# A change to a kernel

A Trainium2 kernel in raw Bass. Each change is traced through the code before it is run; then its result is given, and at the end why.

## The inputs

The reference program's inputs, by name, type and shape:

~~~text
L0_attn_x: float32 [2, 512, 256]
L0_attn_Wq: float32 [3, 256, 256]
L0_attn_Wk: float32 [3, 256, 256]
L0_attn_Wv: float32 [3, 256, 256]
L0_attn_fc_w: float32 [256, 256]
L0_attn_fc_b: float32 [256]
L0_ffn_W_up: float32 [1024, 256]
L0_ffn_W_gate: float32 [1024, 256]
L0_ffn_W_down: float32 [256, 1024]
L1_attn_W_Q: float32 [16, 256, 128]
L1_attn_W_K: float32 [16, 256, 128]
L1_attn_W_V: float32 [16, 256, 128]
L1_attn_W_O: float32 [16, 128, 256]
L1_attn_b_Q: float32 [16, 128]
L1_attn_b_K: float32 [16, 128]
L1_attn_b_V: float32 [16, 128]
L1_attn_b_O: float32 [256]
L1_ffn_weight: float32 [256, 256]
L1_ffn_bias: float32 [256]
~~~

## The kernel

This version passes the check below. Parts that the changes do not touch are left out, as marked.

~~~python
from contextlib import ExitStack
import concourse.bass as bass
from concourse import mybir
F32 = mybir.dt.float32
F32R = mybir.dt.float32r
BF16 = mybir.dt.bfloat16
ALU = mybir.AluOpType
ACT = mybir.ActivationFunctionType
AX = mybir.AxisListType
RADD = bass.bass_isa.ReduceOp.add
P = 128
D = 256
KD = D // P
HALVES = 2
SEQ = 512
CT = SEQ // P
TILES = HALVES * CT
EPS = 1e-5
H0 = 3
DE = 1024
ECH = DE // P
FFN_STEPS = HALVES * ECH
H1 = 16
DH = 128
PAIRS = H1 // 2
WINDOWS = 2 * H1
QSCALE = float(1.0 / (DH ** 0.5))
MASKED = -1e30
W_COLS = KD * 2 * DH
PACK = 4 * W_COLS + 6
QMAX = 127.0
QMIN = -128.0
ROUND = 1.5 * 2.0 ** 23
def build(nc, x, wq0, wk0, wv0, fcT, fcb, wupT, wgateT, wdownT, pack1, bo1, qw, qb, out):
    ctx = ExitStack()
    with ctx:
        def sb(name, shape, dt=F32, where=ctx):
            return where.enter_context(nc.sbuf_tensor(name, shape, dt))
        def sem(name):
            return ctx.enter_context(nc.semaphore(name))
        X = sb("X", [P, TILES, D])
        XN = sb("XN", [P, CT, D])
# ... lines 43 to 68 left out
        tnhalf = sb("tnhalf", [P, 3])
        gdscale = sb("gdscale", [P, 1])
        stage = sb("stage", [P, PACK])
        W_hi = sb("W_hi", [P, 3, KD, 2 * DH], F32R)
# ... lines 73 to 103 left out
        SIL = sb("SIL", [P, 3, SEQ])
        HID = sb("HID", [P, 3, SEQ])
# ... lines 106 to 110 left out
        K_lo = sb("K_lo", [P, 2, SEQ], F32R)
        V_hi = sb("V_hi", [P, TILES, 2 * DH], F32R)
        V_lo = sb("V_lo", [P, TILES, 2 * DH], F32R)
        PR = sb("PR", [P, CT, SEQ])
        PT_hi = sb("PT_hi", [P, CT, SEQ], F32R)
        PT_lo = sb("PT_lo", [P, CT, SEQ], F32R)
        Z_hi = sb("Z_hi", [P, 2, SEQ], F32R)
# ... lines 118 to 126 left out
        XQ_b = sb("XQ_b", [P, TILES, D], BF16)
        XQT = sb("XQT", [P, TILES, KD, P], BF16)
        OUT = sb("OUT", [P, TILES, D])
        bank = [ctx.enter_context(nc.psum_tensor(f"bank{i}", [P, 512], F32)) for i in range(8)]
        ld_x = [sem(f"ld_x{b}") for b in range(HALVES)]
        ld_qk0 = [sem(f"ld_qk0_{h}") for h in range(H0)]
        ld_v0, ld_bias, ld_qw = sem("ld_v0"), sem("ld_bias"), sem("ld_qw")
        ld_w = [sem(f"ld_w{i}") for i in range(3)]
        ld_pack = sem("ld_pack")
        st_out = sem("st_out")
        table_set = sem("table_set")
        pool_step, consts, masks = sem("pool_step"), sem("consts"), sem("masks")
        ln_stats, ln_aggr, ln_var = sem("ln_stats"), sem("ln_aggr"), sem("ln_var")
        ln_rstd, ln_norm = sem("ln_rstd"), sem("ln_norm")
        xt_psum, xt_hi, xt_lo = sem("xt_psum"), sem("xt_hi"), sem("xt_lo")
        x_biased, x_added = sem("x_biased"), sem("x_added")
        qw_step, qw_diag = sem("qw_step"), sem("qw_diag")
        qw_psum, qw_done = sem("qw_psum"), sem("qw_done")
        pj0_psum, pj0_hi, pj0_done = sem("pj0_psum"), sem("pj0_hi"), sem("pj0_done")
        s0_psum, s0_max, s0_exp = sem("s0_psum"), sem("s0_max"), sem("s0_exp")
        e0_hi, e0_lo, r0 = sem("e0_hi"), sem("e0_lo"), sem("r0")
        o0_psum = sem("o0_psum")
        t_abs, t_sum, t_step, t_neg, t_ready = (sem(n) for n in ("t_abs", "t_sum", "t_step", "t_neg", "t_ready"))
        up_psum, gate_psum, silu_done, prod_done = (sem(n) for n in ("up_psum", "gate_psum", "silu_done", "prod_done"))
        hid_hi, hid_lo, down_done = sem("hid_hi"), sem("hid_lo"), sem("down_done")
        wa_hi, wa_dve, wa_pool = sem("wa_hi"), sem("wa_dve"), sem("wa_pool")
        wb_dve, wb_pool, bv_ready = sem("wb_dve"), sem("wb_pool"), sem("bv_ready")
        pj_psum, pj_hi, pj_lo = sem("pj_psum"), sem("pj_hi"), sem("pj_lo")
        s_psum, s_max, s_exp, s_rec, p_norm = (sem(n) for n in ("s_psum", "s_max", "s_exp", "s_rec", "p_norm"))
        t_psum, pt_hi, t_free = sem("t_psum"), sem("pt_hi"), sem("t_free")
        z_psum, z_hi, z_free = sem("z_psum"), sem("z_hi"), sem("z_free")
        o_psum, o_free = sem("o_psum"), sem("o_free")
        q_absmax, q_scale, q_inv, q_clip, q_round = (
            sem(n) for n in ("q_absmax", "q_scale", "q_inv", "q_clip", "q_round"))
        q_ready, qt_psum, qt_done, y_psum = (sem(n) for n in ("q_ready", "qt_psum", "qt_done", "y_psum"))
        y_scaled, y_weighted = sem("y_scaled"), sem("y_weighted")
        y_product = sem("y_product")
        y_out, y_done = sem("y_out"), sem("y_done")
        block = ctx.enter_context(nc.Block())
        def steps(text):
            return [(step[0], int(step[1])) for step in text.split()]
        EVEN_PE = steps("T0 T1 O0 S0 T2 T3 S1 Q0 S2 O1 A0 K1 S3 V2")
        EVEN_ACT = steps("T0 T1 W2 O0 S0 T2 T3 S1 Q0 S2 O1 A0 K1 S3")
        EVEN_DVE = steps("T0 T1 S0 W2 O0 T2 T3 S1 Q0 S2 O1 A0 K1 S3")
        ODD_PE = steps("T0 T1 S0 Q0 T2 T3 S1 S2 K1 A0 S3 V2")
        ODD_ACT = steps("T0 T1 W2 S0 Q0 T2 T3 S1 S2 K1 A0 S3")
        ODD_DVE = steps("T0 T1 S0 W2 Q0 T2 T3 S1 S2 K1 A0 S3")
        ORDERS = {"pe": (EVEN_PE, ODD_PE), "act": (EVEN_ACT, ODD_ACT), "dve": (EVEN_DVE, ODD_DVE)}
        def window_work(engine, ww, first=False, last=False):
            order = ORDERS[engine][ww % 2]
            if last and ww == 2:
                order = [step for step in order if step[0] != "A"] + (steps("A0") if engine == "pe" else [])
            if last and ww == 3 and engine != "pe":
                order = steps("T0 T1 T2 T3 B0 A0")
            for kind, c in order:
                if first and kind == "O":
                    continue
                if last and ((ww >= 2 and kind in "QKV") or (ww == 3 and kind in "SW")):
                    continue
                yield kind, c
        LN_BANKS = {0: (0, 1), 1: (6, 7), 2: (0, 1), 3: (0, 1), 4: (0, 1), 5: (6, 7)}
        GF_USES = 2 * H0
        def y_use(s, j):
            return GF_USES + (j if s == 0 else 2 + 6 * (s - 1) + CT + j)
        def v_use(s, m):
            return GF_USES + 2 + 6 * s + m
        def pj0_bank(use):
            return bank[3 + use % 3]
        def q_bank(t):
            return bank[3 * (t % 2)][:].bitcast(BF16)
        GROUPS = ((0, CT), (CT, CT + 2), (CT + 2, TILES))
        POOL_TILE = CT - 1
        def z_bank(w):
            return bank[1 if isinstance(w, int) and w == WINDOWS - 1 else 6]
        def out_bank(last, r):
            return bank[5 if last and r == 1 else 7]
        def split_mm(pe, dst, a_hi, a_lo, b_hi, b_lo, first, last, share=False):
            pe.matmul(dst, a_hi, b_hi, start=first, stop=False, skip_group_check=share)
            pe.matmul(dst, a_hi, b_lo, start=False, stop=False, skip_group_check=share)
            return pe.matmul(dst, a_lo, b_hi, start=False, stop=last, skip_group_check=share)
        def half_cols(b, c=0, n=CT):
            return slice(b * SEQ + c * P, b * SEQ + (c + n) * P)
        @block.sync
        def _(sp):
            for h in range(H0):
                sp.dma_start(Wk_sb[:, KD * h:KD * (h + 1), :],
                             wk0[h].rearrange("(k p) e -> p k e", p=P)).then_inc(ld_qk0[h], 16)
                if h == 0:
                    sp.dma_start(X[:, 0:CT, :], x[0].rearrange("(c p) d -> p c d", p=P)).then_inc(ld_x[0], 16)
            sp.dma_start(Wv_sb[:], wv0.rearrange("h (k p) e -> p (h k) e", p=P)).then_inc(ld_v0, 16)
            sp.dma_start(fcT_sb[:], fcT.rearrange("(k p) o -> p k o", p=P)).then_inc(ld_v0, 16)
            sp.dma_start(X[:, CT:TILES, :], x[1].rearrange("(c p) d -> p c d", p=P)).then_inc(ld_x[1], 16)
            for i, w in enumerate((wupT, wgateT)):
                sp.dma_start(wraw[:, i, :].rearrange("p (k e) -> p k e", k=KD),
                             w.rearrange("(k p) e -> p k e", p=P)).then_inc(ld_w[i], 16)
            sp.dma_start(wraw[:, 2, :].rearrange("p (k d) -> p k d", k=ECH),
                         wdownT.rearrange("(k p) d -> p k d", p=P)).then_inc(ld_w[2], 16)
            sp.dma_start(stage[:], pack1[0]).then_inc(ld_pack, 16)
            with sp.Fori(1, PAIRS) as p:
# ... lines 226 to 228 left out
            stores = ((y_done, POOL_TILE, 0, POOL_TILE), (y_done, POOL_TILE + 2, *GROUPS[1]),
                      (y_out, 1, POOL_TILE, CT), (y_done, POOL_TILE + 4, *GROUPS[2]))
            for ready, count, t0, t1 in stores:
                sp.wait_ge(ready, count)
                rows = slice(t0 % CT * P, (t0 % CT + t1 - t0) * P)
                sp.dma_start(out[t0 // CT, rows, :].rearrange("(c p) d -> p c d", p=P),
                             OUT[:, t0:t1, :]).then_inc(st_out, 16)
            sp.wait_ge(st_out, 16 * len(stores))
        @block.tensor
        def _(pe):
            def layernorm_turn(k):
                b = k % 2
                b0, b1 = LN_BANKS[k]
                for c in range(CT):
                    pe.wait_ge(ln_norm, CT * k + c + 1)
                    for j, bk in enumerate((b0, b1)):
                        mm = pe.transpose(bank[bk][:, c * P:(c + 1) * P], XN[:, c, j * P:(j + 1) * P], ident[:])
                mm.then_inc(xt_psum, 1)
            pe.wait_ge(consts, 1)
            for g in range(GF_USES):
                h = g % H0
                pe.wait_ge(*((ld_qk0[h], 32) if g < H0 else (ld_v0, 32)))
                if g == 2:
                    layernorm_turn(0)
# ... lines 253 to 255 left out
                for e in range(KD):
                    for d in range(KD):
                        if g < H0:
                            lhs, rhs = Wq_sb[:, KD * h + d, e * P:(e + 1) * P], Wk_sb[:, KD * h + d, :]
                        else:
                            lhs, rhs = Wv_sb[:, KD * h + d, e * P:(e + 1) * P], fcT_sb[:, d, :]
                        mm = pe.matmul(dst[:, e * D:(e + 1) * D], lhs, rhs, start=(d == 0), stop=(d == KD - 1))
                mm.then_inc(pj0_psum, 1)
            def int8_weights():
                pe.wait_ge(qw_diag, 1)
                for j in range(KD):
                    mm = pe.matmul(bank[6][:, j * P:(j + 1) * P], ones[:], diag[:, j, :], start=True, stop=True)
                mm.then_inc(qw_psum, 1)
                pe.wait_ge(qw_diag, 2)
                turned = bank[7][:].bitcast(BF16)
                for o in range(KD):
                    for d in range(KD):
                        mm = pe.transpose(turned[:, d * D + o * P:d * D + (o + 1) * P],
                                          wq_b[:, o, d * P:(d + 1) * P], ident_b[:])
                mm.then_inc(qw_psum, 1)
            def project_y(s):
                b, h = divmod(s, H0)
                pe.wait_ge(xt_lo, 2 * (b + 1))
                for j in range(KD):
                    use = y_use(s, j)
                    pe.wait_ge(pj0_done, use - 2)
                    for k in range(KD):
                        mm = split_mm(pe, pj0_bank(use)[:], GF_hi[:, h, k, j * P:(j + 1) * P],
                                      GF_lo[:, h, k, j * P:(j + 1) * P], XT_hi[:, k, half_cols(b)],
                                      XT_lo[:, k, half_cols(b)], k == 0, k == KD - 1)
                    mm.then_inc(pj0_psum, 1)
            def scores0(s, m):
                b, h = divmod(s, H0)
                i = CT * s + m
                if i >= 3:
                    pe.wait_ge(s0_exp, i - 2)
                for k in range(KD):
                    mm = split_mm(pe, bank[i % 3][:], XT_hi[:, k, half_cols(b, m, 1)], XT_lo[:, k, half_cols(b, m, 1)],
                                  Y_hi[:, k, :], Y_lo[:, k, :], k == 0, k == KD - 1)
                mm.then_inc(s0_psum, 1)
            def values0(s, m):
                b, h = divmod(s, H0)
                use = v_use(s, m)
                pe.wait_ge(pj0_done, use - 2)
                for k in range(KD):
                    mm = split_mm(pe, pj0_bank(use)[:, 0:D], XT_hi[:, k, half_cols(b, m, 1)],
                                  XT_lo[:, k, half_cols(b, m, 1)], GF_hi[:, H0 + h, k, :], GF_lo[:, H0 + h, k, :],
                                  k == 0, k == KD - 1)
                mm.then_inc(pj0_psum, 1)
            def attend0(s):
                b, h = divmod(s, H0)
                if s == 0:
                    pe.wait_ge(xt_lo, 4)
                elif h == 0:
                    pe.wait_ge(qw_done, 2)
                for m in range(CT):
# ... lines 312 to 322 left out
            for s in range(steps0):
# ... lines 324 to 334 left out
                if s == H0:
                    pe.wait_ge(x_added, CT)
                    int8_weights()
                if s + 1 < steps0:
                    project_y(s + 1)
                else:
                    pe.wait_ge(s0_exp, CT * steps0)
                    layernorm_turn(2)
# ... lines 343 to 357 left out
            def down(q):
                b, e = divmod(q, ECH)
                pe.wait_ge(hid_lo, q + 1)
                if e == 0:
                    pe.wait_ge(x_added, CT * (HALVES + b))
                for c in range(CT):
                    dst = bank[6 + c // 2][:, (c % 2) * D:(c % 2 + 1) * D]
                    pe.matmul(dst, HID_hi[:, q % 3, c * P:(c + 1) * P], T_down[:, e, :],
                              start=(e == 0 and c % 2 == 0), stop=False, skip_group_check=True)
                    mm = pe.matmul(dst, HID_lo[:, q % 3, c * P:(c + 1) * P], T_down[:, e, :],
                                   start=False, stop=(e == ECH - 1), skip_group_check=True)
                mm.then_inc(down_done, 1)
# ... lines 370 to 378 left out
            def project_qk(w, ww, which):
                b, h = divmod(ww % 4, 2)
                use3 = 3 * ww + which
                first_pair = isinstance(w, int) and w < 2
                if not (first_pair and use3 < 2):
                    pe.wait_ge(pj_lo, 3 * w + which - 1)
                for k in range(KD):
                    cols = slice(h * DH, (h + 1) * DH)
                    mm = split_mm(pe, bank[use3 % 2][:], W_hi[:, which, k, cols], W_lo[:, which, k, cols],
                                  XT_hi[:, k, half_cols(b)], XT_lo[:, k, half_cols(b)], k == 0, k == KD - 1)
                mm.then_inc(pj_psum, 1)
            def project_v(w, ww):
                b, part = divmod(ww % 4, 2)
                use3 = 3 * ww + 2
                pe.wait_ge(pj_lo, 3 * w + 1)
                for i in range(2):
                    c = 2 * part + i
                    for k in range(KD):
                        mm = split_mm(pe, bank[use3 % 2][:, i * 2 * DH:(i + 1) * 2 * DH],
                                      XT_hi[:, k, half_cols(b, c, 1)], XT_lo[:, k, half_cols(b, c, 1)],
                                      W_hi[:, 2, k, :], W_lo[:, 2, k, :], k == 0, k == KD - 1)
                mm.then_inc(pj_psum, 1)
            def scores(w, ww, c):
# ... lines 402 to 410 left out
                m0 = max(c - 1, 0) * P
                pe.matmul(dst[:, m0:m0 + 2 * P], ident_r[:], causal[:, P:3 * P] if c == 0 else causal[:, 0:2 * P],
                          start=False, stop=False, skip_group_check=True)
                pe.matmul(dst[:, 0:n], Q_hi[:, slot, cols], K_lo[:, slot, 0:n], start=False, stop=False)
                pe.matmul(dst[:, 0:n], Q_lo[:, slot, cols], K_hi[:, slot, 0:n], start=False,
                          stop=True).then_inc(s_psum, 1)
            def turn(w, c):
                pe.wait_ge(p_norm, 4 * w + c + 1)
                pe.wait_ge(t_free, 4 * w + c + 1)
                for j in range(c + 1):
                    mm = pe.transpose(bank[4 + c % 2][:, j * P:(j + 1) * P], PR[:, c, j * P:(j + 1) * P], ident[:])
                mm.then_inc(t_psum, 1)
            def attend(w, ww, p):
# ... lines 424 to 429 left out
                for j in range(CT):
                    q0 = min(j * P, SEQ - 2 * P)
                    v = (slice(None), CT * b + j, slice(h * DH, (h + 1) * DH))
                    mm = split_mm(pe, z_bank(w)[:, q0:SEQ], V_hi[v], V_lo[v], PT_hi[:, j, q0:SEQ], PT_lo[:, j, q0:SEQ],
                                  j == 0, j == CT - 1, share=True)
                mm.then_inc(z_psum, 1)
# ... lines 436 to 448 left out
            def window(p, ww, first=False, last=False):
                w = 4 * p + ww
                for kind, c in window_work("pe", ww, first, last):
                    if kind == "T":
                        turn(w, c)
                    elif kind == "S":
                        scores(w + 1, ww + 1, c)
                    elif kind == "A":
                        attend(w, ww % 4, p + ww // 4)
                    elif kind == "V":
                        if ww == 2:
                            pe.wait_ge(wa_pool, 2 * p + 4)
                        project_v(w + 2, ww + 2)
                    elif kind == "O":
                        project_out(p, 0 if ww == 2 else 1, c)
                    elif kind in "QK":
                        if ww == 2:
                            pe.wait_ge(wa_dve, 2 * p + 3 + c)
# ... lines 467 to 472 left out
            def int8_linear(g):
# ... lines 474 to 480 left out
                for t in range(*GROUPS[g]):
                    pe.wait_ge(qt_done, t + 1)
                    if t >= 2:
                        pe.wait_ge(*((y_scaled, t - 1) if t - 2 < CT else (y_product, t - 1 - CT)))
                    for k in range(KD):
                        mm = pe.matmul(bank[1 + t % 2][:, 0:D], XQT[:, t, k, :], wqT[:, k, :],
# ... lines 487 to 515 left out
        def _(act):
# ... lines 517 to 522 left out
            def layernorm_hi(k):
                b = k % 2
                act.wait_ge(xt_psum, k + 1)
                for j, bk in enumerate(LN_BANKS[k]):
                    act.copy(XT_hi[:, j, half_cols(b)], bank[bk][:]).then_inc(xt_hi, 1)
            for g in range(GF_USES):
                act.wait_ge(pj0_psum, g + 1)
                act.mul(GF_hi[:, g, :, :].rearrange("p k e -> p (k e)"), pj0_bank(g)[:],
                        1.0 / D ** 0.5 if g < H0 else 1.0 / H0).then_inc(pj0_hi, 1)
                if g == 1:
                    layernorm_hi(0)
            def y_hi(s):
                for j in range(KD):
                    use = y_use(s, j)
                    act.wait_ge(pj0_psum, use + 1)
                    act.copy(Y_hi[:, j, :], pj0_bank(use)[:]).then_inc(pj0_hi, 1)
            y_hi(0)
            for s in range(HALVES * H0):
                def exp0(m):
                    i = CT * s + m
                    act.wait_ge(s0_max, i + 1)
                    if s > 0:
                        act.wait_ge(e0_lo, CT * (s - 1) + m + 1)
                    act.activation(E0[:, m, :], bank[i % 3][:], ACT.Exp, bias=nmax0[:, m:m + 1], scale=1.0,
                                   accum_out=sum0[:, m:m + 1]).then_inc(s0_exp, 1)
                def v_hi(m):
                    use = v_use(s, m)
                    act.wait_ge(pj0_psum, use + 1)
                    act.wait_ge(r0, CT * s + m + 1)
                    act.activation(V0_hi[:, m, :], pj0_bank(use)[:, 0:D], ACT.Copy,
                                   scale=rec0[:, m:m + 1]).then_inc(pj0_hi, 1)
# ... lines 554 to 564 left out
            def silu(q):
                act.wait_ge(up_psum, q + 1)
                if q >= 3:
                    act.wait_ge(prod_done, q - 2)
                act.activation(SIL[:, q % 3, :], bank[2 + q % 2][:], ACT.Silu, scale=tscale[:, 0:1]).then_inc(silu_done, 1)
            def hidden_hi(q):
                act.wait_ge(prod_done, q + 1)
                if q >= 3:
                    act.wait_ge(down_done, q - 2)
                act.copy(HID_hi[:, q % 3, :], HID[:, q % 3, :]).then_inc(hid_hi, 1)
# ... lines 575 to 589 left out
            def project_hi(w, ww, which):
                b, h = divmod(ww % 4, 2)
                use3 = 3 * ww + which
                act.wait_ge(pj_psum, 3 * w + which + 1)
                src = bank[use3 % 2][:]
                if which == 2:
                    t0 = CT * b + 2 * h
                    ins = act.copy(V_hi[:, t0:t0 + 2, :].rearrange("p t e -> p (t e)"), src)
                else:
                    dst = (Q_hi, K_hi)[which][:, ww % 2, :]
                    ins = act.activation(dst, src, ACT.Identity, bias=bqk[:, 2 * which + h:2 * which + h + 1], scale=1.0)
                ins.then_inc(pj_hi, 1)
            def exp1(w, c):
                act.wait_ge(s_max, 4 * w + c + 1)
                act.activation(PR[:, c, 0:(c + 1) * P], bank[2 + c % 2][:, 0:(c + 1) * P], ACT.Exp,
                               bias=nmax1[:, c:c + 1], scale=1.0, accum_out=sum1[:, c:c + 1]).then_inc(s_exp, 1)
            def probs_hi(w, c):
                act.wait_ge(t_psum, 4 * w + c + 1)
                act.copy(PT_hi[:, 0:c + 1, c * P:(c + 1) * P],
                         bank[4 + c % 2][:, 0:(c + 1) * P].rearrange("p (j q) -> p j q", q=P)).then_inc(pt_hi, 1)
            def z_high(w, h):
                act.wait_ge(z_psum, w + 1)
                act.activation(Z_hi[:, h, :], z_bank(w)[:], ACT.Identity, bias=bv[:, h:h + 1], scale=1.0).then_inc(z_hi, 1)
# ... lines 613 to 621 left out
            def window(p, ww, first=False, last=False):
                w = 4 * p + ww
                for kind, c in window_work("act", ww, first, last):
                    if kind == "T":
                        probs_hi(w, c)
                    elif kind == "S":
                        exp1(w + 1, c)
                    elif kind == "A":
                        if ww % 4 == 0:
                            act.wait_ge(bv_ready, p + ww // 4 + 1)
                        z_high(w, ww % 2)
                    elif kind == "B":
                        z_high(w - 1, 0)
                    elif kind in "QK":
                        if ww == 2:
                            act.wait_ge(wa_dve, 2 * p + 3 + c)
                        project_hi(w + 2, ww + 2, c)
                    elif kind == "W":
                        if first:
                            layernorm_hi(5)
                        project_hi(w + 1, ww + 1, c)
            def quantised(g):
                act.wait_ge(q_round, g + 1)
                for t in range(*GROUPS[g]):
                    act.activation(XQ_b[:, t, :], XQ2[:, t % CT, :], ACT.Copy, bias=-ROUND, scale=1.0).then_inc(q_ready, 1)
            def int8_turned(g):
                for t in range(*GROUPS[g]):
                    act.wait_ge(qt_psum, t + 1)
                    act.copy(XQT[:, t, :, :].rearrange("p k n -> p (k n)"), q_bank(t)[:, 0:D]).then_inc(qt_done, 1)
            def scale_tokens():
                act.wait_ge(q_scale, 1)
                for t in range(CT):
                    act.wait_ge(y_psum, t + 1)
                    act.activation(OUT[:, t, :], bank[1 + t % 2][:, 0:D], ACT.Copy,
                                   scale=xs[:, t:t + 1]).then_inc(y_scaled, 1)
# ... lines 657 to 668 left out
        def _(pool):
# ... lines 670 to 682 left out
            def rstd(k, c0=0, c1=CT):
                pool.wait_ge(ln_var, k + 1 + (c0 > 0))
                pool.tensor_tensor(ln_rs[:, c0:c1], ln_ve[:, c0:c1], neg_half[:, c0:c1], ALU.pow).then_inc(ln_rstd, 1)
            def add_bias(k, bias, c0=0, c1=CT):
                b = k % 2
                pool.wait_ge(ln_norm, CT * k + c1)
                for c in range(c0, c1):
                    t = CT * b + c
                    pool.tensor_tensor(X[:, t, :], X[:, t, :], bias[:], ALU.add).then_inc(x_biased, 1)
            rstd(0)
            pool.wait_ge(ld_bias, 48)
# ... lines 694 to 696 left out
            for s in range(HALVES * H0):
                for m in range(CT):
                    pool.wait_ge(e0_hi, CT * s + m + 1)
                    pool.tensor_tensor(E0_lo[:, m, :], E0[:, m, :], E0_hi[:, m, :], ALU.subtract).then_inc(e0_lo, 1)
                    if s == H0 + 1 and m == 1:
                        rstd(2)
# ... lines 703 to 705 left out
            def split_a(p, i):
                pool.wait_ge(wa_hi, 3 * p + i + 1)
                pool.tensor_tensor(W_lo[:, i, :, :].rearrange("p k e -> p (k e)"),
                                   stage[:, i * W_COLS:(i + 1) * W_COLS],
                                   W_hi[:, i, :, :].rearrange("p k e -> p (k e)"), ALU.subtract).then_inc(wa_pool, 1)
            def split_b(p):
                pool.wait_ge(wb_dve, p + 1)
                pool.tensor_tensor(WO_lo[:].rearrange("p h o -> p (h o)"), stage[:, 3 * W_COLS:4 * W_COLS],
                                   WO_hi[:].rearrange("p h o -> p (h o)"), ALU.subtract).then_inc(wb_pool, 1)
            for q in range(FFN_STEPS):
                pool.wait_ge(hid_hi, q + 1)
                if q >= 3:
                    pool.wait_ge(down_done, q - 2)
                pool.tensor_tensor(HID_lo[:, q % 3, :], HID[:, q % 3, :], HID_hi[:, q % 3, :],
                                   ALU.subtract).then_inc(hid_lo, 1)
                if q == 1:
                    rstd(3)
# ... lines 723 to 728 left out
            def normalise(w, part):
                pool.wait_ge(s_rec, 2 * w + part + 1)
                if part == 0:
                    pool.tensor_tensor(PR[:, 0, 0:P], PR[:, 0, 0:P], rec1[:, 0:1].to_broadcast([P, P]),
                                       ALU.mult).then_inc(p_norm, 1)
                    for c in range(1, CT - 1):
                        pool.tensor_scalar(PR[:, c, 0:(c + 1) * P], PR[:, c, 0:(c + 1) * P], rec1[:, c:c + 1], 1.0,
                                           ALU.mult, ALU.mult).then_inc(p_norm, 1)
                else:
                    pool.tensor_tensor(PR[:, CT - 1, 0:P], PR[:, CT - 1, 0:P],
                                       rec1[:, CT - 1:CT].to_broadcast([P, P]), ALU.mult)
# ... lines 740 to 777 left out
        def _(dve):
            def ln_statistics(k, c0=0, c1=CT):
                b = k % 2
                for c in range(c0, c1):
                    dve.bn_stats(ln_st[:, c, :], X[:, CT * b + c, :]).then_inc(ln_stats, 1)
            def ln_variance(k, c0=0, c1=CT):
                dve.wait_ge(ln_stats, CT * k + c1)
                for c in range(c0, c1):
                    dve.bn_aggr(ln_mv[:, c, :], ln_st[:, c, :]).then_inc(ln_aggr, 1)
                dve.wait_ge(ln_aggr, CT * k + c1)
                dve.tensor_scalar(ln_ve[:, c0:c1], ln_mv[:, c0:c1, 1], EPS, None, ALU.add).then_inc(ln_var, 1)
            def ln_normalise(k, c0=0, c1=CT, part=0):
                b = k % 2
                dve.wait_ge(ln_rstd, k + 1 + part)
                for c in range(c0, c1):
                    dve.tensor_scalar(XN[:, c, :], X[:, CT * b + c, :], ln_mv[:, c, 0:1], ln_rs[:, c:c + 1],
                                      ALU.subtract, ALU.mult).then_inc(ln_norm, 1)
            def layernorm(k):
                ln_statistics(k)
                ln_variance(k)
                ln_normalise(k)
            def layernorm_lo(k, signals=(xt_lo, xt_lo)):
                b = k % 2
                for j, bk in enumerate(LN_BANKS[k]):
                    dve.wait_ge(xt_hi, 2 * k + j + 1)
                    dve.tensor_tensor(XT_lo[:, j, half_cols(b)], bank[bk][:], XT_hi[:, j, half_cols(b)],
                                      ALU.subtract).then_inc(signals[j], 1)
            dve.wait_ge(ld_x[0], 16)
            layernorm(0)
            def int8_weights(step):
                if step == 0:
                    dve.wait_ge(ld_qw, 16)
                    dve.tensor_reduce(qam[:], qw_sb[:], AX.X, ALU.max, apply_absolute_value=True).then_inc(qw_step, 1)
                elif step == 1:
                    dve.wait_ge(qw_step, 1)
                    dve.tensor_scalar(qws[:], qam[:], 1e-8, 1.0 / QMAX, ALU.max, ALU.mult).then_inc(qw_step, 1)
                    dve.wait_ge(qw_step, 2)
                    dve.reciprocal(qinv[:], qws[:]).then_inc(qw_step, 1)
                    for k in range(KD):
                        last = dve.tensor_scalar(diag[:, k, :], ident[:], qws[:, k:k + 1], None, ALU.mult)
                    last.then_inc(qw_diag, 1)
                elif step == 2:
                    dve.wait_ge(qw_step, 3)
                    for k in range(KD):
                        dve.tensor_scalar(qw_sb[:, k, :], qw_sb[:, k, :], qinv[:, k:k + 1], QMAX, ALU.mult,
                                          ALU.min).then_inc(qw_step, 1)
                elif step == 3:
                    dve.wait_ge(qw_step, 5)
                    dve.tensor_scalar(qw_sb[:], qw_sb[:], QMIN, ROUND, ALU.max, ALU.add).then_inc(qw_step, 1)
                    dve.wait_ge(qw_step, 6)
                    dve.tensor_scalar(wq_b[:], qw_sb[:], ROUND, None, ALU.subtract).then_inc(qw_diag, 1)
                else:
                    dve.wait_ge(qw_psum, 1)
                    dve.tensor_copy(ws_bc[:], bank[6][:, 0:D]).then_inc(qw_done, 1)
                    dve.wait_ge(qw_psum, 2)
                    dve.tensor_copy(wqT[:].rearrange("p k o -> p (k o)"),
                                    bank[7][:].bitcast(BF16)[:, 0:KD * D]).then_inc(qw_done, 1)
            dve.wait_ge(consts, 1)
            for g in range(GF_USES):
                dve.wait_ge(pj0_hi, g + 1)
                dve.scalar_tensor_tensor(GF_lo[:, g, :, :].rearrange("p k e -> p (k e)"), pj0_bank(g)[:],
                                         1.0 / D ** 0.5 if g < H0 else 1.0 / H0,
                                         GF_hi[:, g, :, :].rearrange("p k e -> p (k e)"),
                                         ALU.mult, ALU.subtract).then_inc(pj0_done, 1)
                if g == 1:
                    layernorm_lo(0)
# ... lines 844 to 851 left out
            def y_low(s):
                for j in range(KD):
                    use = y_use(s, j)
                    acts[0] += 1
                    dve.wait_ge(pj0_hi, acts[0])
                    dve.tensor_tensor(Y_lo[:, j, :], pj0_bank(use)[:], Y_hi[:, j, :],
                                      ALU.subtract).then_inc(pj0_done, 1)
            def max0(s, m):
                i = CT * s + m
                dve.wait_ge(s0_psum, i + 1)
                dve.tensor_reduce(nmax0[:, m:m + 1], bank[i % 3][:], AX.X, ALU.max, negate=True).then_inc(s0_max, 1)
            def after_exp0(s, m):
                i = CT * s + m
                dve.wait_ge(s0_exp, i + 1)
                dve.reciprocal(rec0[:, m:m + 1], sum0[:, m:m + 1]).then_inc(r0, 1)
                dve.tensor_copy(E0_hi[:, m, :], E0[:, m, :]).then_inc(e0_hi, 1)
            def v_low(s, m):
                use = v_use(s, m)
                acts[0] += 1
                dve.wait_ge(pj0_hi, acts[0])
                dve.scalar_tensor_tensor(V0_lo[:, m, :], pj0_bank(use)[:, 0:D], rec0[:, m:m + 1], V0_hi[:, m, :],
                                         ALU.mult, ALU.subtract).then_inc(pj0_done, 1)
            def ternary_abs(i):
                dve.wait_ge(ld_w[i], 16)
                dve.tensor_reduce(w_abs[:, i:i + 1], wraw[:, i, :], AX.X, ALU.add,
                                  apply_absolute_value=True).then_inc(t_abs, 1)
            def ternary_scales():
                dve.wait_ge(t_sum, 1)
                dve.tensor_scalar(tscale[:], w_sum[:], 1.0 / (DE * D), 1e-8, ALU.mult, ALU.add).then_inc(t_step, 1)
                dve.wait_ge(t_step, 1)
                dve.tensor_scalar(thalf[:], tscale[:], 0.5, None, ALU.mult)
                dve.tensor_scalar(tnhalf[:], tscale[:], -0.5, None, ALU.mult)
                dve.tensor_scalar(gdscale[:], tscale[:, 1:2], tscale[:, 2:3], None, ALU.mult).then_inc(t_step, 1)
            def ternary(i, dst):
                dve.wait_ge(t_step, 2)
                if i > 0:
                    dve.wait_ge(t_ready, i)
                dve.tensor_scalar(tneg[:], wraw[:, i, :], tnhalf[:, i:i + 1], None, ALU.is_lt).then_inc(t_neg, 1)
                dve.wait_ge(t_neg, i + 1)
                dve.scalar_tensor_tensor(dst, wraw[:, i, :], thalf[:, i:i + 1], tneg[:], ALU.is_gt,
                                         ALU.subtract).then_inc(t_ready, 1)
            def add_half(b, stage_no, psum_of, scalar=None):
                for c in range(CT):
                    t = CT * b + c
                    dve.wait_ge(x_biased, CT * (b + 1)) if stage_no == 0 else None
                    src = bank[6 + c // 2][:, (c % 2) * D:(c % 2 + 1) * D]
                    if scalar is None:
                        dve.tensor_tensor(X[:, t, :], src, X[:, t, :], ALU.add).then_inc(x_added, 1)
                    else:
                        dve.scalar_tensor_tensor(X[:, t, :], src, scalar, X[:, t, :], ALU.mult,
                                                 ALU.add).then_inc(x_added, 1)
                dve.wait_ge(x_added, CT * (HALVES * stage_no + b + 1))
            T_up2 = T_up[:].rearrange("p k e -> p (k e)")
            T_gate2 = T_gate[:].rearrange("p k e -> p (k e)")
            T_down2 = T_down[:].rearrange("p k e -> p (k e)")
            extra = {0: [lambda: ternary_abs(0), lambda: int8_weights(0), lambda: int8_weights(1)],
                     1: [lambda: ternary_abs(1), lambda: ternary_abs(2), lambda: int8_weights(2),
                         lambda: int8_weights(3)],
                     2: [ternary_scales, lambda: ternary(0, T_up2)],
                     3: [lambda: ternary(1, T_gate2)],
                     4: [lambda: ternary(2, T_down2)]}
            y_low(0)
            for s in range(HALVES * H0):
                for m in range(CT):
                    max0(s, m)
                    if m == CT - 1:
                        v_low(s, 0)
                    if m >= 1:
                        after_exp0(s, m - 1)
                    if m == CT - 1:
                        v_low(s, 1)
                    if s == H0 + 1 and m == 0:
                        ln_statistics(2)
                    if s == H0 + 1 and m == 1:
                        ln_variance(2)
                after_exp0(s, CT - 1)
                for m in range(2, CT):
                    v_low(s, m)
                if s == 0:
                    layernorm_lo(1)
                if s == H0:
                    int8_weights(4)
                if s == H0 + 1:
                    dve.wait_ge(xt_psum, 2)
                    ln_normalise(2)
                if s + 1 < HALVES * H0:
                    y_low(s + 1)
                for f in extra.get(s, []):
                    f()
                if s == H0 - 1:
                    dve.wait_ge(o0_psum, 1)
                    add_half(0, 0, None)
            def load_a(p, part):
                raw = stage[:, part * W_COLS:(part + 1) * W_COLS]
                high = W_hi[:, part, :, :].rearrange("p k e -> p (k e)")
                low = W_lo[:, part, :, :].rearrange("p k e -> p (k e)")
                b0 = 4 * W_COLS + 2 * part
                if part == 0:
                    dve.wait_ge(ld_pack, 16 * p + 16)
                    dve.tensor_scalar(high, raw, QSCALE, None, ALU.mult).then_inc(wa_hi, 1)
                    dve.tensor_scalar(bqk[:, 0:2], stage[:, b0:b0 + 2], QSCALE, None, ALU.mult)
                    dve.wait_ge(wa_hi, 3 * p + 1)
                    dve.scalar_tensor_tensor(low, raw, QSCALE, high, ALU.mult, ALU.subtract).then_inc(wa_dve, 1)
                elif part == 1:
                    dve.tensor_copy(high, raw).then_inc(wa_hi, 1)
                    dve.tensor_copy(bqk[:, 2:4], stage[:, b0:b0 + 2]).then_inc(wa_dve, 1)
                else:
                    dve.tensor_copy(high, raw).then_inc(wa_hi, 1)
            def load_bv(p):
                dve.wait_ge(ld_pack, 16 * p + 16)
                dve.tensor_copy(bv[:], stage[:, 4 * W_COLS + 4:4 * W_COLS + 6]).then_inc(bv_ready, 1)
            def load_b(p):
                dve.tensor_copy(WO_hi[:].rearrange("p h o -> p (h o)"),
                                stage[:, 3 * W_COLS:4 * W_COLS]).then_inc(wb_dve, 1)
            layernorm_lo(2)
            dve.wait_ge(o0_psum, 2)
            add_half(1, 0, None)
            for q in range(FFN_STEPS):
                dve.wait_ge(gate_psum, q + 1)
                dve.wait_ge(silu_done, q + 1)
                if q >= 3:
                    dve.wait_ge(hid_lo, q - 2)
                dve.tensor_tensor(HID[:, q % 3, :], bank[4 + q % 2][:], SIL[:, q % 3, :],
                                  ALU.mult).then_inc(prod_done, 1)
                if q == ECH - 2:
                    layernorm_lo(3)
                if q == 0:
                    ln_statistics(3)
                if q == 1:
                    ln_variance(3)
                if q == 2:
                    dve.wait_ge(xt_psum, 3)
                    ln_normalise(3)
                if q in (3, 4, 5):
                    load_a(0, q - 3)
                if q == ECH + 1:
                    dve.wait_ge(down_done, ECH)
                    add_half(0, 1, None, gdscale[:, 0:1])
                if q == ECH + 2:
                    ln_statistics(4)
                if q == ECH + 3:
                    ln_variance(4)
                if q == ECH + 4:
                    dve.wait_ge(xt_psum, 4)
                    ln_normalise(4)
                if q == FFN_STEPS - 2:
                    layernorm_lo(4)
            dve.memset(PT_hi[:, CT - 1, 2 * P:3 * P].bitcast(F32), 0.0).then_inc(t_free, 1)
            dve.memset(PT_lo[:, CT - 1, 2 * P:3 * P].bitcast(F32), 0.0).then_inc(t_free, 1)
            def project_lo(w, ww, which):
                b, h = divmod(ww % 4, 2)
                use3 = 3 * ww + which
                dve.wait_ge(pj_hi, 3 * w + which + 1)
                src = bank[use3 % 2][:]
                if which == 2:
                    t0 = CT * b + 2 * h
                    flat = lambda t: t[:, t0:t0 + 2, :].rearrange("p t e -> p (t e)")
                    ins = dve.tensor_tensor(flat(V_lo), src, flat(V_hi), ALU.subtract)
                else:
                    hi, lo = ((Q_hi, Q_lo), (K_hi, K_lo))[which]
                    ins = dve.scalar_tensor_tensor(lo[:, ww % 2, :], src, bqk[:, 2 * which + h:2 * which + h + 1],
                                                   hi[:, ww % 2, :], ALU.add, ALU.subtract)
                ins.then_inc(pj_lo, 1)
            def max1(w, c):
                dve.wait_ge(s_psum, 4 * w + c + 1)
                dve.tensor_reduce(nmax1[:, c:c + 1], bank[2 + c % 2][:, 0:(c + 1) * P], AX.X, ALU.max,
                                  negate=True).then_inc(s_max, 1)
            def recip1(w, part):
                c0, c1 = ((0, CT - 1), (CT - 1, CT))[part]
                dve.wait_ge(s_exp, 4 * w + c1)
                dve.reciprocal(rec1[:, c0:c1], sum1[:, c0:c1]).then_inc(s_rec, 1)
            def probs_lo(w, c):
                dve.wait_ge(pt_hi, 4 * w + c + 1)
                dve.tensor_tensor(PT_lo[:, 0:c + 1, c * P:(c + 1) * P],
                                  bank[4 + c % 2][:, 0:(c + 1) * P].rearrange("p (j q) -> p j q", q=P),
                                  PT_hi[:, 0:c + 1, c * P:(c + 1) * P], ALU.subtract).then_inc(t_free, 1)
            def z_low(w, h):
                dve.wait_ge(z_hi, w + 1)
                dve.scalar_tensor_tensor(Z_lo[:, h, :], z_bank(w)[:], bv[:, h:h + 1], Z_hi[:, h, :], ALU.add,
                                         ALU.subtract).then_inc(z_free, 1)
            def add_out(p, b, r, last=False):
                dve.wait_ge(o_psum, 4 * p + 2 * b + r + 1)
                rows = X[:, CT * b + 2 * r:CT * b + 2 * r + 2, :].rearrange("p t d -> p (t d)")
                dve.tensor_tensor(rows, out_bank(last, r)[:], rows, ALU.add).then_inc(o_free, 1)
            project_lo(0, 0, 0)
            project_lo(0, 0, 1)
            dve.wait_ge(down_done, FFN_STEPS)
            add_half(1, 1, None, gdscale[:, 0:1])
            max1(0, 0)
            max1(0, 1)
            project_lo(0, 0, 2)
            ln_statistics(5)
            ln_variance(5)
            project_lo(1, 1, 0)
            max1(0, 2)
            dve.wait_ge(xt_psum, 5)
            ln_normalise(5)
            project_lo(1, 1, 1)
            recip1(0, 0)
            max1(0, 3)
            recip1(0, 1)
            def window(p, ww, first=False, last=False):
                w = 4 * p + ww
                for kind, c in window_work("dve", ww, first, last):
                    if kind == "T":
                        probs_lo(w, c)
                    elif kind == "S":
                        max1(w + 1, c)
                        if first and c == 1:
                            load_bv(0)
                            load_b(0)
                        if c == CT - 2 and ww == 1 and not last:
                            dve.wait_ge(pj_lo, 12 * p + 10)
                            load_a(p + 1, 0)
                        if c == CT - 2 and ww % 2 == 1:
                            recip1(w + 1, 0)
                        if last and ww == 2 and c == CT - 1:
                            dve.wait_ge(o_free, 4 * PAIRS - 2)
                            ln_statistics(6, 0, 2)
                        if c == CT - 1:
                            recip1(w + 1, 1)
                    elif kind == "A":
                        if ww % 4 == 0:
                            dve.wait_ge(bv_ready, p + ww // 4 + 1)
                        z_low(w, ww % 2)
                    elif kind == "B":
                        z_low(w - 1, 0)
                    elif kind == "O":
                        add_out(p, 0 if ww == 2 else 1, c)
                        if ww == 4 and c == 1:
                            dve.wait_ge(z_free, 4 * p + 5)
                            load_bv(p + 1)
                            load_b(p + 1)
                    elif kind in "QK":
                        project_lo(w + 2, ww + 2, c)
                        if kind == "K" and ww == 1 and not last:
                            dve.wait_ge(pj_lo, 12 * p + 11)
                            load_a(p + 1, 1)
                    elif kind == "W":
                        if first:
                            layernorm_lo(5, (z_free, o_free))
                        project_lo(w + 1, ww + 1, c)
                        if ww == 2 and not last:
                            load_a(p + 1, 2)
                    if ww % 2 == 0 and ((kind == "O" and c == 1) if not (first or last) else
                                        (kind == "S" and c == CT - 2)):
                        recip1(w + 1, 0)
# ... lines 1099 to 1105 left out
            def token_absmax(g):
                t0, t1 = GROUPS[g]
                dve.wait_ge(ln_norm, CT * 6 + t1)
                dve.tensor_reduce(xam[:, t0:t1], XN[:, t0 % CT:t0 % CT + t1 - t0, :], AX.X, ALU.max,
                                  apply_absolute_value=True).then_inc(q_absmax, 1)
            def token_scale(g):
                t0, t1 = GROUPS[g]
                dve.wait_ge(q_absmax, g + 1)
                dve.tensor_scalar(xs[:, t0:t1], xam[:, t0:t1], 1.0 / QMAX, 1e-12, ALU.mult, ALU.max).then_inc(q_scale, 1)
            def token_inverse(g):
                t0, t1 = GROUPS[g]
                dve.wait_ge(q_scale, g + 1)
                dve.reciprocal(xinv[:, t0:t1], xs[:, t0:t1]).then_inc(q_inv, 1)
            def clip_above(g):
                dve.wait_ge(q_inv, g + 1)
                if g == 1:
                    dve.wait_ge(q_round, 1)
                for t in range(*GROUPS[g]):
                    c = t % CT
                    last = dve.tensor_scalar(XQ1[:, c, :], XN[:, c, :], xinv[:, t:t + 1], QMAX, ALU.mult, ALU.min)
                last.then_inc(q_clip, 1)
            def clip_below(g):
                t0, t1 = GROUPS[g]
                c = slice(t0 % CT, t0 % CT + t1 - t0)
                dve.wait_ge(q_clip, g + 1)
                if g == 1:
                    dve.wait_ge(q_ready, CT)
                dve.tensor_scalar(XQ2[:, c, :], XQ1[:, c, :], QMIN, ROUND, ALU.max, ALU.add).then_inc(q_round, 1)
            def dequantise(g):
                for t in range(*GROUPS[g]):
                    dve.wait_ge(y_psum, t + 1)
                    dve.scalar_tensor_tensor(OUT[:, t, :], bank[1 + t % 2][:, 0:D], xs[:, t:t + 1], ws_bc[:],
                                             ALU.mult, ALU.mult).then_inc(y_product, 1)
            def finish(g):
                for t in range(*GROUPS[g]):
                    if t == POOL_TILE:
                        continue
                    dve.wait_ge(*((y_weighted, t + 1) if t < CT else (y_product, t + 1 - CT)))
                    dve.wait_ge(x_biased, 2 * TILES + t + 1)
                    dve.tensor_tensor(OUT[:, t, :], OUT[:, t, :], X[:, t, :], ALU.add).then_inc(y_done, 1)
            window(0, 0, first=True)
            dve.wait_ge(x_biased, 2 * TILES)
            with dve.Fori(0, PAIRS - 1) as p:
                for ww in range(1, 5):
# ... lines 1150 to 1181 left out
def kernel(**inputs):
# ... lines 1183 to 1185 left out
    def arr(name):
        return np.ascontiguousarray(inputs[name])
    def by_pair(w):
        w = w.reshape(PAIRS, 2, KD, P, DH).transpose(0, 3, 2, 1, 4)
        return w.reshape(PAIRS, P, W_COLS)
    wo = arr("L1_attn_W_O").reshape(PAIRS, 2, DH, D).transpose(0, 2, 1, 3).reshape(PAIRS, P, W_COLS)
    biases = [arr(f"L1_attn_b_{n}").reshape(PAIRS, 2, DH).transpose(0, 2, 1) for n in "QKV"]
    pack = np.concatenate([by_pair(arr(f"L1_attn_W_{n}")) for n in "QKV"] + [wo] + biases, axis=2)
    arrays = {
        "x": arr("L0_attn_x"),
# ... lines 1196 to 1204 left out
    aps = [nc.dram_tensor(n, a.shape, mybir.dt.from_np(a.dtype), kind="ExternalInput").ap() for n, a in arrays.items()]
    out = nc.dram_tensor("out", (HALVES, SEQ, D), F32, kind="ExternalOutput").ap()
# ... lines 1207 to 1209 left out
~~~

## The check

Each version is built for the chip and then run in the instruction-level simulator with its race detector on. The run must end, and the outputs must be finite and agree with the reference within bounds. A version can fail by a data race, a semaphore race, a deadlock, NaN or inf, wrong values, a read of memory that it has not written, or a refusal by the build. The simulator fills memory that was never written with NaN and refuses most reads of bytes that still belong to an earlier tile.

## Change 1, to the kernel above

~~~diff
--- before.py
+++ after.py
@@ -165,23 +165,22 @@
         block = ctx.enter_context(nc.Block())
         def steps(text):
             return [(step[0], int(step[1])) for step in text.split()]
-        EVEN_PE = steps("T0 T1 O0 S0 T2 T3 S1 Q0 S2 O1 A0 K1 S3 V2")
+        EVEN_PE = steps("T0 T1 S0 O0 T2 T3 S1 Q0 S2 O1 A0 K1 S3 V2")
         EVEN_ACT = steps("T0 T1 W2 O0 S0 T2 T3 S1 Q0 S2 O1 A0 K1 S3")
         EVEN_DVE = steps("T0 T1 S0 W2 O0 T2 T3 S1 Q0 S2 O1 A0 K1 S3")
         ODD_PE = steps("T0 T1 S0 Q0 T2 T3 S1 S2 K1 A0 S3 V2")
         ODD_ACT = steps("T0 T1 W2 S0 Q0 T2 T3 S1 S2 K1 A0 S3")
         ODD_DVE = steps("T0 T1 S0 W2 Q0 T2 T3 S1 S2 K1 A0 S3")
+        LAST = {"pe": (steps("T0 T1 S0 S1 O0 T2 T3 S2 O1 S3 A0"), steps("T0 T1 T2 T3 A0")),
+                "act": (steps("T0 T1 W2 S0 S1 T2 T3 S2 S3"), steps("T0 T1 T2 T3 B0 A0")),
+                "dve": (steps("T0 T1 S0 S1 W2 O0 T2 T3 S2 O1 S3"), steps("T0 T1 T2 T3 B0 A0"))}
         ORDERS = {"pe": (EVEN_PE, ODD_PE), "act": (EVEN_ACT, ODD_ACT), "dve": (EVEN_DVE, ODD_DVE)}
         def window_work(engine, ww, first=False, last=False):
             order = ORDERS[engine][ww % 2]
-            if last and ww == 2:
-                order = [step for step in order if step[0] != "A"] + (steps("A0") if engine == "pe" else [])
-            if last and ww == 3 and engine != "pe":
-                order = steps("T0 T1 T2 T3 B0 A0")
+            if last and ww >= 2:
+                order = LAST[engine][ww - 2]
             for kind, c in order:
                 if first and kind == "O":
-                    continue
-                if last and ((ww >= 2 and kind in "QKV") or (ww == 3 and kind in "SW")):
                     continue
                 yield kind, c
         LN_BANKS = {0: (0, 1), 1: (6, 7), 2: (0, 1), 3: (0, 1), 4: (0, 1), 5: (6, 7)}
@@ -890,10 +889,11 @@
                 dve.wait_ge(t_neg, i + 1)
                 dve.scalar_tensor_tensor(dst, wraw[:, i, :], thalf[:, i:i + 1], tneg[:], ALU.is_gt,
                                          ALU.subtract).then_inc(t_ready, 1)
-            def add_half(b, stage_no, psum_of, scalar=None):
+            def add_half(b, stage_no, scalar=None):
+                if stage_no == 0:
+                    dve.wait_ge(x_biased, CT * (b + 1))
                 for c in range(CT):
                     t = CT * b + c
-                    dve.wait_ge(x_biased, CT * (b + 1)) if stage_no == 0 else None
                     src = bank[6 + c // 2][:, (c % 2) * D:(c % 2 + 1) * D]
                     if scalar is None:
                         dve.tensor_tensor(X[:, t, :], src, X[:, t, :], ALU.add).then_inc(x_added, 1)
@@ -904,12 +904,23 @@
             T_up2 = T_up[:].rearrange("p k e -> p (k e)")
             T_gate2 = T_gate[:].rearrange("p k e -> p (k e)")
             T_down2 = T_down[:].rearrange("p k e -> p (k e)")
-            extra = {0: [lambda: ternary_abs(0), lambda: int8_weights(0), lambda: int8_weights(1)],
-                     1: [lambda: ternary_abs(1), lambda: ternary_abs(2), lambda: int8_weights(2),
-                         lambda: int8_weights(3)],
-                     2: [ternary_scales, lambda: ternary(0, T_up2)],
-                     3: [lambda: ternary(1, T_gate2)],
-                     4: [lambda: ternary(2, T_down2)]}
+            def weights_between(s):
+                if s == 0:
+                    ternary_abs(0)
+                    int8_weights(0)
+                    int8_weights(1)
+                elif s == 1:
+                    ternary_abs(1)
+                    ternary_abs(2)
+                    int8_weights(2)
+                    int8_weights(3)
+                elif s == 2:
+                    ternary_scales()
+                    ternary(0, T_up2)
+                elif s == 3:
+                    ternary(1, T_gate2)
+                elif s == 4:
+                    ternary(2, T_down2)
             y_low(0)
             for s in range(HALVES * H0):
                 for m in range(CT):
@@ -936,11 +947,10 @@
                     ln_normalise(2)
                 if s + 1 < HALVES * H0:
                     y_low(s + 1)
-                for f in extra.get(s, []):
-                    f()
+                weights_between(s)
                 if s == H0 - 1:
                     dve.wait_ge(o0_psum, 1)
-                    add_half(0, 0, None)
+                    add_half(0, 0)
             def load_a(p, part):
                 raw = stage[:, part * W_COLS:(part + 1) * W_COLS]
                 high = W_hi[:, part, :, :].rearrange("p k e -> p (k e)")
@@ -965,7 +975,7 @@
                                 stage[:, 3 * W_COLS:4 * W_COLS]).then_inc(wb_dve, 1)
             layernorm_lo(2)
             dve.wait_ge(o0_psum, 2)
-            add_half(1, 0, None)
+            add_half(1, 0)
             for q in range(FFN_STEPS):
                 dve.wait_ge(gate_psum, q + 1)
                 dve.wait_ge(silu_done, q + 1)
@@ -986,7 +996,7 @@
                     load_a(0, q - 3)
                 if q == ECH + 1:
                     dve.wait_ge(down_done, ECH)
-                    add_half(0, 1, None, gdscale[:, 0:1])
+                    add_half(0, 1, gdscale[:, 0:1])
                 if q == ECH + 2:
                     ln_statistics(4)
                 if q == ECH + 3:
@@ -1005,8 +1015,8 @@
                 src = bank[use3 % 2][:]
                 if which == 2:
                     t0 = CT * b + 2 * h
-                    flat = lambda t: t[:, t0:t0 + 2, :].rearrange("p t e -> p (t e)")
-                    ins = dve.tensor_tensor(flat(V_lo), src, flat(V_hi), ALU.subtract)
+                    low, high = (v[:, t0:t0 + 2, :].rearrange("p t e -> p (t e)") for v in (V_lo, V_hi))
+                    ins = dve.tensor_tensor(low, src, high, ALU.subtract)
                 else:
                     hi, lo = ((Q_hi, Q_lo), (K_hi, K_lo))[which]
                     ins = dve.scalar_tensor_tensor(lo[:, ww % 2, :], src, bqk[:, 2 * which + h:2 * which + h + 1],
@@ -1036,7 +1046,7 @@
             project_lo(0, 0, 0)
             project_lo(0, 0, 1)
             dve.wait_ge(down_done, FFN_STEPS)
-            add_half(1, 1, None, gdscale[:, 0:1])
+            add_half(1, 1, gdscale[:, 0:1])
             max1(0, 0)
             max1(0, 1)
             project_lo(0, 0, 2)
~~~

### Trace

1. Hunks in the diff's order.
   - `EVEN_PE`: `O0 S0` becomes `S0 O0`. This touches bank 2 (scores, c = 0), bank 7 (output projection), `s_psum`, `o_psum`.
   - `LAST` replaces the filters for `last` with `ww >= 2`. This touches banks 2 to 5 and 7, `PR`, `nmax1`, `sum1`, and the order of T, S, W, O, A, B.
   - `add_half`: the unused argument goes and the `x_biased` wait is hoisted.
   - `extra` becomes `weights_between`.
   - The `add_half` callers lose `None`.
   - `project_lo`: `flat` becomes a generator over `V_lo`, `V_hi`.

2. The old and new lists for the last ww = 2, expanded by hand.
   - Old PE: dropping A, Q, K, V and appending A0 gives T0 T1 O0 S0 T2 T3 S1 S2 O1 S3 A0. New: T0 T1 S0 S1 O0 T2 T3 S2 O1 S3 A0.
   - Old ACT: T0 T1 W2 O0 S0 T2 T3 S1 S2 O1 S3. New: T0 T1 W2 S0 S1 T2 T3 S2 S3. The printed ACT `window` has branches T, S, A, B, QK and W and none for O, so losing O0 and O1 removes nothing.
   - Old DVE: T0 T1 S0 W2 O0 T2 T3 S1 S2 O1 S3. New: T0 T1 S0 S1 W2 O0 T2 T3 S2 O1 S3.
   - Each work item remains exactly once. S1 moves ahead of T2 and T3 on all three engines.

3. The last ww = 3. The old PE list filters ODD_PE to T0 T1 T2 T3 A0; the new one is the same. ACT and DVE keep T0 T1 T2 T3 B0 A0. The last pair is p = 7, with `WINDOWS` = 32, so ww = 3 is w = 31. An index `ww - 2` of 2 would need a last window with ww = 4, which would be w = 32, beyond the 32 windows. The calling loop is partly left out, but the count supports indices 0 and 1 only.

4. Does S0 before O0 close a cycle in the loop (ww = 2, 4)? PE: T0 T1 S0 O0. DVE: T0 T1 S0 W2 O0, so DVE already waits for `s_psum` in `max1` before taking `add_out`. ACT: T0 T1 W2 S0. W2 on ACT waits for `pj_psum` from PE's V2 of the window before. The K part that S0 needs was converted by K1 of the window before. No item before S0 on ACT or DVE needs `o_psum`. The order therefore agrees better than before, and no cycle appears.

5. Could S0 have leaned on a wait inside `project_out`? The lines of `scores` with its waits, and most of `project_out`, are left out. `ODD_PE` has T0 T1 S0 with no O at all, and its operands and bank have the same recurrence: S0 follows the window before's A0, S3, V2 in both. Its bank is 2 and `project_out`'s is 7. The printed lists give S0 no dependency on O0, so this suspicion ends at the odd windows' identical position, with the unseen waits unverified.

6. Does O0 lose anything by coming later? It reads Z and WO. `load_b(p + 1)` runs on DVE only after `add_out(..., 1)` at ww = 4, which waited for `o_psum` of O1. `z_high` in A0 waits for `z_psum`, which PE issues after O1. Both stay later than O0.

7. Last ww = 2, w = 30: exp1(31, 1) writes `PR[:, 1, 0:256]`. Who still reads it? PE's T1 of w = 30 transposes it. ACT passes `probs_hi(30, 1)`, waiting `t_psum >= 4*30 + 2 = 122`, before S1. The increment sits on the last transpose of that turn, and the Trainium skill ("TensorE: Matmul & The Clock Gate") says matmuls complete in program order, so the read is over. T2 and T3 read `PR[:, 2]` and `PR[:, 3]`. Pool's `normalise(30, 0)` wrote row 1 before `p_norm`, which T1 waited for; part 1 printed so far writes row `CT - 1` = 3. Closed by the `t_psum` wait.

8. `nmax1[:, 1:2]` is overwritten by `max1(31, 1)`. Its old reader is exp1(30, 1). DVE has already done `recip1(30, 1)` in window 29, waiting `s_exp >= 4*30 + 4 = 124`, which covers exp1(30, 1) at 122. Closed.

9. `sum1[:, 1:2]` is overwritten by exp1(31, 1). Its old reader is `recip1(30, 0)`. That reciprocal's `s_rec` led to Pool's normalisation, `p_norm`, T1 and the `t_psum` wait of step 7. Closed by a completion chain, not by issue order alone.

10. Bank 3 is written by scores(31, 1). Its previous users are max1(30, 3) and exp1(30, 3). exp1 followed `s_max`, and its completion makes `s_exp` 124. ACT runs it in window 29's S3. Pool's normalisation of row 3 comes later than that; T1's `p_norm` needs only part 0, so PE's own guard is the wait in `scores`, which is left out. An i − 2 style wait of 124 would already be reachable, because nothing in window 30 produces it. So no deadlock comes from it, and the moved call carries the same c and w and thus the same threshold.

11. Do T2 and T3 still proceed? `turn(30, 2)` waits `t_free >= 123`. The two memsets give 2, so 121 DVE conversions suffice, ending in `probs_lo(30, 0)`. T3 needs `probs_lo(30, 1)`. Both precede S1 on DVE. S1 on DVE needs PE's S1, issued before T2; ACT's S1 needs DVE's `s_max`. Then all three go on: DVE W2 needs ACT W2, which is earlier than S0. DVE O0 needs PE O0, issued after S1. No loop.

12. The statistics hook: at S3, DVE waits `o_free >= 4 * PAIRS - 2` = 30. `layernorm_lo(5, ...)` gives 1, pairs 0 to 6 give 28, O0 gives 30. O0 precedes S3, and `ln_statistics(6, 0, 2)` reads X tiles 0 and 1, which r = 0 updates. `recip1(31, 0)` fires at S2 by the `first or last` branch, after S0 to S2, waiting 127. Both hooks key on S2 and S3, whose mutual order is kept. `rec1` columns 0 to 2 were read by Pool before T2, which DVE passed through `probs_lo`.

13. Bank 1: DVE W2 (use3 = 11, bank 1) comes before `z_bank(31)`. W2 still precedes S2 and its `recip1(31, 0)`, which T0 of w = 31 needs through Pool, and `attend(31)` follows that. The relation to the former order is kept.

14. `output` banks: both O calls in the window use `add_out` without `last`, so bank 7, apart from T's banks 4 and 5 and S's 2 and 3. No new pair shares a bank × quadrant without the existing handshakes.

15. `add_half`: the old wait repeated the same threshold `CT * (b + 1)` four times; once before the loop covers all four. The calls (0,0), (1,0), (0,1,gdscale), (1,1,gdscale) bind `scalar` correctly, and stage 0 gets `None`.

16. `weights_between`: s = 0 to 4 repeat the lists item for item; s = 5 does nothing, as `extra.get(s, [])` did. `T_up2` and the others are defined above it. `project_lo` yields `low` from `V_lo` and `high` from `V_hi`; order and operands match.

17. Weighing. The riskiest new access is exp1(31, 1) into `PR` row 1 before T2 and T3, closed by `act.wait_ge(t_psum, 4 * w + c + 1)` for T1. The remaining doubt is the unseen waits in `scores` and `project_out`. No fault was found, so the forecast is a pass.

Verdict before the run: it passes the check (chance of passing: 92 in 100).

### Result

The version passed the check.

## Why change 1 passed

A near version failed with a data race:

~~~text
RaceCondition: Single-core race (core 0)
READ(Z_hi) without proper synchronization with prior op WRITE(Z_hi) which is Activation instruction #162, but this READ is only synchronized with Activation instructions through #160.
Prior Instruction I-2682 : ACT Activation wait:S[z_psum]>=R[Activation_tmp_2608] out=[dt.float32r@Z_hi_set:[[1024, 128], [1, 512]]] in=[dt.float32@bank6_set:[[512, 128], [1, 512]], dt.float32@bv_set:[[2, 128], [1, 1]], 1, 0] func=ActivationFunctionType.Identity  update:S[z_hi]++1
[cut]
~~~

From that version to this one (the hunks that bear on the fault; 8 others are left out):

~~~diff
--- before.py
+++ after.py
@@ -166,5 +166,5 @@
         def steps(text):
             return [(step[0], int(step[1])) for step in text.split()]
-        EVEN_PE = steps("T0 T1 S0 O0 T2 T3 S1 Q0 S2 A0 K1 S3 V2 O1")
+        EVEN_PE = steps("T0 T1 S0 O0 T2 T3 S1 Q0 S2 O1 A0 K1 S3 V2")
         EVEN_ACT = steps("T0 T1 W2 O0 S0 T2 T3 S1 Q0 S2 O1 A0 K1 S3")
         EVEN_DVE = steps("T0 T1 S0 W2 O0 T2 T3 S1 Q0 S2 O1 A0 K1 S3")
~~~

The easiest place to break is `Z_hi` in even windows. `z_high(w, ww % 2)` reuses slot 0 at ww = 2 and 4, while `project_out` must still use the pair of Z slots of the previous batch half. ACT has no branch for O. Its printed guard is `act.wait_ge(z_psum, w + 1)`, met by `mm.then_inc(z_psum, 1)` in `attend`. This guard protects the old Z only if every O stands before A0 on the PE. `EVEN_PE` keeps `O0 ... O1 A0`, and `LAST` ends `O1 S3 A0`. The Trainium skill ("TensorE: Matmul & The Clock Gate") states that matmuls complete in program order, so a met `z_psum` means the reads by O0 and O1 are over. The order comes from the code and the completion rule from that page.

The near version had `A0 K1 S3 V2 O1`. Its A0 raised `z_psum` first, so ACT could overwrite slot 0 before or during O1. The message names that write (wait on `z_psum`, input `bank6`, update `z_hi`) and a read of `Z_hi` synchronised only through Activation #160, not #162. The reading instruction is cut off; it is likely a matmul of O1. Besides the race, O1 could take the new head's Z. Moving O0 behind S0 leaves it before A0, so it is harmless.

On a chip. No chip run of this version is shown, and a pass in the simulator leaves that open.

The trace in hindsight. The forecast was right. Step 6 decided it: "`z_high` in A0 waits for `z_psum`, which PE issues after O1". It names the guard that the near version lost, but speaks only of O0 and does not add that matmuls complete in order; step 7 cites that rule for `PR`. Step 17 ranked the `PR` write highest, while the near run shows the Z slots to be the tested risk. Steps 5, 10 and 14 rest partly on left-out lines of `scores` and `project_out`; the pass settles those doubts for the simulator only. Recounted: `t_free` 123 from 2 + 121, `o_free` 30 from 1 + 28 + 1, and `recip1(31, 0)` at 127.

To carry over. When the output projection is moved in a PE order list, check that every read of a Z slot stays before the attend whose `z_psum` releases ACT to overwrite that slot. Check the special order of the last windows as well.
